# A change to a kernel

A Trainium2 kernel in Tile for eight cores. Each change is traced through the code before it is run; then its result is given, and at the end why.

## The inputs

From the reference program:

~~~python
kernel_name = 'mk_adaln_d1_jaxref_r8_c24b73'
~~~

The reference program's inputs, by name, type and shape, before any split over the cores:

~~~text
L0_attn_x: bfloat16 [4, 512, 256]
L0_attn_wq: bfloat16 [256, 256]
L0_attn_wk: bfloat16 [256, 256]
L0_attn_wv: bfloat16 [256, 256]
L0_attn_wo: bfloat16 [256, 256]
L0_ffn_gate_w: bfloat16 [32, 256]
L0_ffn_gate_up_proj: bfloat16 [32, 192, 256]
L0_ffn_down_proj: bfloat16 [32, 256, 96]
L0_ffn_shared_gate_w: bfloat16 [512, 256]
L0_ffn_shared_up_w: bfloat16 [512, 256]
L0_ffn_shared_down_w: bfloat16 [256, 512]
L0_ffn_shared_expert_gate_w: bfloat16 [1, 256]
L0_c: bfloat16 [4, 256]
L0_wmod: bfloat16 [256, 1536]
~~~

## The kernel

This version passes the check below.

~~~python
import concourse.bass as bass
import concourse.tile as tile
from concourse import mybir
from concourse.masks import make_identity
AF = mybir.ActivationFunctionType
ALU = mybir.AluOpType
AX = mybir.AxisListType
ET = mybir.EngineType
BF = mybir.dt.bfloat16
F32 = mybir.dt.float32
I32 = mybir.dt.int32
HEADROOM = 80.0
MAX_SPREAD = 148.0
FLAG_BITS = 0x3F7D70A4
EARLY = 3
GROUPS = [list(range(8))]
SIDES = ("left", "right")
def input_shard_spec():
    allc = ("core_a", "core_b", "hbm")
    return {
        "L0_attn_x": (("core_a", "core_b"), None, None),
        "L0_c": (("core_a", "core_b"), None),
        "L0_ffn_gate_up_proj": (allc, None, None),
        "L0_ffn_down_proj": (allc, None, None),
        "L0_ffn_shared_gate_w": (allc, None),
        "L0_ffn_shared_up_w": (allc, None),
        "L0_ffn_shared_down_w": (None, allc),
    }
def kernel(tc, ins, outs):
    nc = tc.nc
    x = ins["L0_attn_x"]
    wq, wk, wv, wo = (ins["L0_attn_w" + s] for s in "qkvo")
    gw = ins["L0_ffn_gate_w"]
    gu = ins["L0_ffn_gate_up_proj"]
    dn = ins["L0_ffn_down_proj"]
    sgw, suw, sdw = ins["L0_ffn_shared_gate_w"], ins["L0_ffn_shared_up_w"], ins["L0_ffn_shared_down_w"]
    segw = ins["L0_ffn_shared_expert_gate_w"]
    cin, wmod = ins["L0_c"], ins["L0_wmod"]
    out = outs[0]
    import contextlib
    with contextlib.ExitStack() as st:
        man = contextlib.ExitStack()
        man.enter_context(tc.manual_schedule(engines={ET.PE, ET.Activation, ET.DVE, ET.Pool}))
        cp = st.enter_context(tc.tile_pool(name="const", bufs=1))
        wp = st.enter_context(tc.tile_pool(name="work", bufs=2))
        pa = st.enter_context(tc.tile_pool(name="pacc", bufs=2, space=bass.MemoryType.PSUM))
        pt = st.enter_context(tc.tile_pool(name="ptp", bufs=2, space=bass.MemoryType.PSUM))
        pbx = [contextlib.ExitStack() for _ in range(2)]
        pbs = [pbx[i].enter_context(tc.tile_pool(name=f"pbig{i}", bufs=1, space=bass.MemoryType.PSUM, side=SIDES[i])) for i in range(2)]
        pms = [None, None]
        def to_moe(i):
            pbx[i].close()
            pms[i] = st.enter_context(tc.tile_pool(name=f"pmoe{i}", bufs=2, space=bass.MemoryType.PSUM, side=SIDES[i]))
        def big(i):
            return pbs[i % 2].tile([128, 1024], F32, name="big", tag="big")
        def acc():
            return pa.tile([128, 512], F32, name="acc", tag="acc")
        def tp(shape, dt):
            return pt.tile(shape, dt, name="tp", tag="tp")
        x_sb = cp.tile([128, 4, 256], BF, name="x_sb")
        xv = x[0].rearrange("(t p) d -> p t d", p=128)
        nc.sync.dma_start(out=x_sb[:, 0:2], in_=xv[:, 0:2])
        nc.scalar.dma_start(out=x_sb[:, 2:4], in_=xv[:, 2:4])
        w_sb = {nm: cp.tile([128, 2, 256], BF, name="w_sb_" + nm) for nm in "kqvo"}
        def wload(eng, nm, w):
            eng.dma_start(out=w_sb[nm][:], in_=w.rearrange("(b p) i -> p b i", p=128))
        cT = cp.tile([128, 2], BF, name="cT")
        nc.scalar.dma_start(out=cT[:], in_=cin[0].rearrange("(k p) -> p k", p=128))
        wload(nc.sync, "k", wk)
        wload(nc.scalar, "q", wq)
        wm = cp.tile([128, 2, 1536], BF, name="wm")
        wmv = wmod.rearrange("(k p) j -> p k j", p=128)
        gu_sb = cp.tile([128, 6, 256], BF, name="gu_sb")
        nc.sync.dma_start(out=wm[:, :, 0:512], in_=wmv[:, :, 0:512])
        nc.sync.dma_start(out=gu_sb[:], in_=gu.rearrange("e n d -> (e n) d").rearrange("(j p) d -> p j d", p=128))
        wload(nc.sync, "v", wv)
        dn_sb = cp.tile([128, 4, 2, 96], BF, name="dn_sb")
        nc.sync.dma_start(out=dn_sb[:].rearrange("p e b f -> p (e b) f"),
                          in_=dn.rearrange("e n d -> (e n) d").rearrange("(j p) d -> p j d", p=128))
        nc.sync.dma_start(out=wm[:, :, 512:1536], in_=wmv[:, :, 512:1536])
        sh_sb = cp.tile([128, 256], BF, name="sh_sb")
        nc.sync.dma_start(out=sh_sb[0:64], in_=sgw[:, :])
        nc.sync.dma_start(out=sh_sb[64:128], in_=suw[:, :])
        sd_sb = cp.tile([128, 2, 64], BF, name="sd_sb")
        nc.sync.dma_start(out=sd_sb[:], in_=sdw.rearrange("(b p) f -> p b f", p=128))
        gw_sb = cp.tile([33, 256], BF, name="gw_sb")
        nc.sync.dma_start(out=gw_sb[0:32], in_=gw[:, :])
        nc.sync.dma_start(out=gw_sb[32:33], in_=segw[:, :])
        wload(nc.sync, "o", wo)
        pid_sp = nc.sync.partition_id()
        own_sp = pid_sp % 2
        x_own = cp.tile([128, 2, 256], BF, name="x_own")
        nc.sync.dma_start(out=x_own[:], in_=x[0, bass.ds(own_sp * 256, 256), :].rearrange("(t p) d -> p t d", p=128))
        own_pe = nc.tensor.partition_id() % 2
        own_off = own_pe * 256
        wz = cp.tile([128, 512], BF, name="wz")
        ws = cp.tile([128, 1], F32, name="ws")
        wqT = cp.tile([128, 2, 16, 32], BF, name="wqT")
        wkT = cp.tile([128, 2, 16, 32], BF, name="wkT")
        identf = cp.tile([128, 128], F32, name="identf")
        ident = cp.tile([128, 128], BF, name="ident")
        mhalf = cp.tile([128, 4], F32, name="mhalf")
        ones16 = cp.tile([128, 1], F32, name="ones16")
        head = cp.tile([128, 1], F32, name="head")
        hmask = cp.tile([128, 4, 32], BF, name="hmask")
        bones = cp.tile([128, 80], F32, name="bones")
        bo4 = cp.tile([128, 4], F32, name="bo4")
        vaug = cp.tile([128, 4, 16, 17], BF, name="vaug")
        sel = cp.tile([128, 9, 128], BF, name="sel")
        modB = cp.tile([128, 6], F32, name="modB")
        gb = cp.tile([128, 256], F32, name="gb")
        gbr = cp.tile([128, 256], F32, name="gbr")
        gbm = cp.tile([128, 256], F32, name="gbm")
        gbn = cp.tile([128, 256], F32, name="gbn")
        screp = cp.tile([128, 2, 128], BF, name="screp")
        woT = cp.tile([128, 2, 256], BF, name="woT")
        gwf = cp.tile([128, 256], BF, name="gwf")
        cbs = [cp.tile([128, 128], BF, name=f"cb{t}") for t in range(2)]
        sdd = cp.tile([128, 2, 2, 64], BF, name="sdd")
        gwT = cp.tile([128, 2, 33], BF, name="gwT")
        gs_sb = cp.tile([128, 4, 4, 128], BF, name="gs_sb")
        ds_sb = cp.tile([128, 4, 256], BF, name="ds_sb")
        mv = cp.tile([128, 4, 2], F32, name="mv")
        h_tok = cp.tile([128, 4, 256], BF, name="h_tok")
        rstd = cp.tile([128, 4], F32, name="rstd")
        vcp, acp, gcp = nc.vector.tensor_copy, nc.scalar.copy, nc.gpsimd.tensor_copy
        def warm(n, cols=512):
            p = pt.tile([128, 512], F32, name="tp", tag="tp")
            for _ in range(n):
                nc.tensor.matmul(p[:, 0:cols], wz[:, 0:128], wz[:, 0:cols], start=True, stop=True)
        nc.vector.memset(wz[:], 0.0)
        nc.scalar.activation(ws[:], wz[:, 0:1], AF.Tanh)
        make_identity(nc, identf[:])
        nc.gpsimd.memset(mhalf[:], -0.5)
        nc.gpsimd.memset(bones[:], 0.0)
        nc.gpsimd.memset(hmask[:], 0.0)
        warm(6)
        nc.vector.memset(wkT[:], 0.0)
        nc.vector.memset(wqT[:], 0.0)
        qM = cp.tile([128, 2, 4, 4, 128], BF, name="qM")
        nc.gpsimd.memset(qM[:, 0, 2:4], 0.0)
        nc.gpsimd.memset(qM[:, 1], 0.0)
        bst = [cp.tile([128, 6], F32, name=f"bst{i}") for i in range(4)]
        def bn(i):
            nc.vector.bn_stats(bst[i][:], x_sb[:, i, :])
        def aggr(i):
            nc.vector.bn_aggr(mv[:, i, :], bst[i][:])
        def rs(i):
            nc.vector.tensor_scalar(rstd[:, i:i + 2], mv[:, i:i + 2, 1], 1e-5, None, op0=ALU.add)
            nc.gpsimd.tensor_tensor(rstd[:, i:i + 2], rstd[:, i:i + 2], mhalf[:, 0:2], op=ALU.pow)
        def norm(i):
            nc.vector.tensor_scalar(h_tok[:, i, :], x_sb[:, i, :], mv[:, i, 0:1], rstd[:, i:i + 1],
                                    op0=ALU.subtract, op1=ALU.mult)
        def wtr(nm, alloc=None):
            p = (alloc or tp)([128, 2, 256], BF)
            for k in range(2):
                for b in range(2):
                    nc.tensor.transpose(p[:, k, b * 128:(b + 1) * 128], w_sb[nm][:, b, k * 128:(k + 1) * 128], ident[:])
            return p
        def wev(p, dst, padded, engs):
            for k in range(2):
                if padded:
                    engs[k](dst[:, k, :, 0:16], p[:, k, :].rearrange("p (h d) -> p h d", d=16))
                else:
                    engs[k](dst[:, k, :], p[:, k, :])
        vcp(ident[:], identf[:])
        bn(0)
        bn(1)
        aggr(0)
        bn(2)
        aggr(1)
        rs(0)
        bn(3)
        aggr(2)
        aggr(3)
        rs(2)
        nc.vector.tensor_reduce(ones16[:], identf[:, 16:128:32], axis=AX.X, op=ALU.add)
        nc.vector.tensor_reduce(bo4[:], identf[:].rearrange("p (g r) -> p g r", g=4)[:, :, 0:16], axis=AX.X, op=ALU.add)
        nc.vector.tensor_scalar(head[:], ones16[:], HEADROOM, None, op0=ALU.mult)
        hc = cp.tile([128, 2], F32, name="hc")
        nc.vector.tensor_scalar(hc[:], cT[:], 0.5, None, op0=ALU.mult)
        thc = cp.tile([128, 2], F32, name="thc")
        nc.scalar.activation(thc[:], cT[:], AF.Tanh, scale=0.5)
        norm(0)
        norm(1)
        sc = cp.tile([128, 2], BF, name="sc")
        nc.vector.scalar_tensor_tensor(sc[:], thc[:], 1.0, hc[:], op0=ALU.add, op1=ALU.mult)
        wev(wtr("k"), wkT, True, (acp, acp))
        wev(wtr("q"), wqT, True, (acp, acp))
        norm(2)
        norm(3)
        modA = cp.tile([128, 4], F32, name="modA")
        pmA = tp([128, 4], F32)
        for q in range(2):
            for b in range(2):
                for k in range(2):
                    nc.tensor.matmul(pmA[:, 2 * q + b:2 * q + b + 1], wm[:, k, q * 256 + b * 128:q * 256 + b * 128 + 128],
                                     sc[:, k:k + 1], start=k == 0, stop=k == 1)
        vcp(modA[:, 0:2], pmA[:, 0:2])
        nc.vector.tensor_scalar(modA[:, 2:4], pmA[:, 2:4], 1.0, None, op0=ALU.add)
        vcp(hmask[:, :, 16], bo4[:])
        vcp(bones[:].rearrange("p (b r) -> p b r", r=20)[:, :, 0:4], bo4[:].unsqueeze(1).to_broadcast([128, 4, 4]))
        mine = [cp.tile([128, 3, 2, 128], BF, name=f"mine{k}") for k in range(2)]
        mine_d = cp.tile([128, 768], BF, name="mine_d")
        mine_s = cp.tile([128, 512], BF, name="mine_s")
        every = [cp.tile([128, 8, 768], BF, name=f"every{k}") for k in range(2)]
        every_d = cp.tile([128, 8, 768], BF, name="every_d")
        every_s = cp.tile([128, 8, 512], BF, name="every_s")
        def gutr(k):
            p = tp([128, 768], BF)[:] if k else pa.tile([128, 1024], BF, name="acc", tag="acc")[:, 0:768]
            for j in range(6):
                nc.tensor.transpose(p[:, j * 128:(j + 1) * 128], gu_sb[:, j, k * 128:(k + 1) * 128], ident[:])
            return p.rearrange("p (e g f c) -> p g f e c", e=4, g=2, f=3)
        def guev(p, k, g, cpy):
            cpy(mine[k][:, :, g, :].rearrange("p f (e c) -> p f e c", e=4), p[:, g])
        def spread(f, dst, src):
            with tc.collective(replica_groups=GROUPS, shared_outs=[dst[:]], sems=1, stream="w%d" % f) as cc:
                (recv,) = cc.sems
                inc = cc.remote_dma_broadcast_einops(dst[:], src, remote_sem=recv, repeat="R p f -> S p R f")
                cc.wait_inc(recv, inc, acquire=[dst[:]])
        hT = cp.tile([128, 2, 512], BF, name="hT")
        hb = [pbs[i].tile([128, 2048], BF, name="big", tag="big") for i in range(2)]
        hp = [hb[k][:, 0:512] for k in range(2)]
        def htr(i):
            for k in range(2):
                nc.tensor.transpose(hp[k][:, i * 128:(i + 1) * 128], h_tok[:, i, k * 128:(k + 1) * 128], ident[:])
        wvT = cp.tile([128, 2, 256], BF, name="wvT")
        dcp = cp.tile([128, 2, 3, 4, 32], BF, name="dcp")
        for i in range(4):
            htr(i)
        nc.vector.tensor_scalar(hT[:, 0, :], hp[0], modA[:, 2:3], modA[:, 0:1], op0=ALU.mult, op1=ALU.add)
        nc.scalar.activation(hT[:, 1, :], hp[1], AF.Identity, scale=modA[:, 3:4], bias=modA[:, 1:2])
        hold = {}
        pmS = cp.tile([128, 6], F32, name="pmS")
        def mod_a(qi):
            misc, q = hold["misc"], (3, 4, 2)[qi]
            for b in range(2):
                for k in range(2):
                    nc.tensor.matmul(misc[:, 2 * qi + b:2 * qi + b + 1], wm[:, k, q * 256 + b * 128:q * 256 + b * 128 + 128],
                                     sc[:, k:k + 1], start=k == 0, stop=k == 1)
        def mod_ev():
            vcp(pmS[:], hold["misc"][:, 0:6])
        def gwt_pe():
            for k in range(2):
                nc.tensor.matmul(hold["misc"][:, 64 + 33 * k:97 + 33 * k], gwf[:, k * 128:(k + 1) * 128], ident[:, 0:33], start=True, stop=True)
        def gwt_dve():
            vcp(gwT[:].rearrange("p k e -> p (k e)"), hold["misc"][:, 64:130])
        def gb_pe():
            p = hold["gb"] = acc()[:, 0:256]
            for k in range(2):
                nc.tensor.matmul(p, screp[:, k, :], wm[:, k, 1280:1536], start=k == 0, stop=k == 1)
        def gb_act():
            acp(gbr[:], hold["gb"])
        def mod_dve():
            sg = cp.tile([128, 2], F32, name="sga")
            mg = cp.tile([128, 2], F32, name="mga")
            src = pmS[:, 4:6]
            nc.vector.tensor_scalar(sg[:], src, 0.0, 2.0, op0=ALU.is_ge, op1=ALU.mult)
            nc.vector.tensor_scalar(mg[:], src, 0.25, None, op0=ALU.max)
            vcp(modB[:, 0:2], pmS[:, 0:2])
            nc.vector.scalar_tensor_tensor(mg[:], src, -1.0, mg[:], op0=ALU.mult, op1=ALU.max)
            nc.vector.tensor_scalar(modB[:, 2:4], pmS[:, 2:4], 1.0, None, op0=ALU.add)
            nc.vector.scalar_tensor_tensor(modB[:, 4:6], sg[:], -1.0, mg[:], op0=ALU.add, op1=ALU.mult)
            for b in range(2):
                nc.vector.tensor_scalar(w_sb["o"][:, b, :], w_sb["o"][:, b, :], modB[:, 4 + b:5 + b], None, op0=ALU.mult)
        nc.gpsimd.memset(vaug[:, :, :, 16:17], 1.0)
        kT = cp.tile([128, 4, 512], BF, name="kT")
        qT = cp.tile([128, 4, 256], BF, name="qT")
        kab = cp.tile([128, 4], F32, name="kab")
        ksum = cp.tile([128, 4], F32, name="ksum")
        qab = cp.tile([128, 4, 256], BF, name="qab")
        ubd = cp.tile([128, 4, 128], BF, name="ubd")
        def kproj(b, p):
            for k in range(2):
                nc.tensor.matmul(p, wkT[:, k, 4 * b:4 * b + 4, :].rearrange("p h d -> p (h d)"), hT[:, k, :], start=k == 0, stop=k == 1)
        def kevac(b, p, on_act):
            if on_act:
                nc.scalar.activation(kT[:, b, :], p, AF.Identity, bias=ones16[:], accum_out=ksum[:, b:b + 1])
            else:
                nc.vector.tensor_scalar(kT[:, b, :], p, ones16[:], 0.0, op0=ALU.add, op1=ALU.add, accum_out=ksum[:, b:b + 1])
        def kmax_r(b, eng=nc.vector):
            eng.tensor_reduce(kab[:, b:b + 1], kT[:, b, :], axis=AX.X, op=ALU.max, apply_absolute_value=True)
        def kmax_p(b, p):
            nc.vector.tensor_reduce(kab[:, b:b + 1], p, axis=AX.X, op=ALU.max, apply_absolute_value=True)
        def kmax_u(b):
            nc.vector.tensor_scalar(ubd[:, b, :], hmask[:].rearrange("p g r -> p (g r)"), kab[:, b:b + 1], -1.0, op0=ALU.mult, op1=ALU.mult)
        def kmax(b):
            kmax_r(b)
            kmax_u(b)
        pq = {}
        def qproj(b, slot):
            for k in range(2):
                nc.tensor.matmul(pq[b], wqT[:, k, 4 * b:4 * b + 4, :].rearrange("p h d -> p (h d)"),
                                 hT[:, k, bass.ds(own_off, 256)], start=slot == 0 and k == 0, stop=k == 1, skip_group_check=True)
        def qabs(b, src, n=1):
            nc.scalar.activation(qab[:, b:b + n, :].rearrange("p b q -> p (b q)"), src, AF.Abs)
        def bound(b):
            nc.tensor.matmul(pq[b], ubd[:, b, :], qab[:, b, :], start=False, stop=True, skip_group_check=True)
        def vproj(i2):
            p = tp([128, 2, 256], F32)
            for j in range(2):
                i = 2 * i2 + j
                for k in range(2):
                    nc.tensor.matmul(p[:, j, :], hT[:, k, i * 128:(i + 1) * 128], wvT[:, k, :], start=k == 0, stop=k == 1)
            return p
        def vevac(i2, p, cpy):
            cpy(vaug[:, 2 * i2:2 * i2 + 2, :, 0:16], p[:].rearrange("p t (h d) -> p t h d", d=16))
        units = [(t, b, gp) for t in range(2) for b in range(4) for gp in range(2)]
        sbuf = {}
        pv = {}
        def masked(u):
            return u >= 4
        def qmask(t, b, cpy=gcp, gs=range(4)):
            for g in gs:
                cpy(qM[32 * g:32 * g + 32, t, b, g, :], qT[32 * g:32 * g + 32, b, t * 128:(t + 1) * 128])
        def scores(u, s):
            t, b, gp = units[u]
            for kt in range(4):
                if masked(u):
                    nc.tensor.matmul(s[:, kt * 256:(kt + 1) * 256], kT[:, b, kt * 128:(kt + 1) * 128],
                                     qM[:, t, b, 2 * gp:2 * gp + 2, :].rearrange("p g q -> p (g q)"), start=True, stop=True)
                    continue
                for j in range(2):
                    g = 2 * gp + j
                    nc.tensor.matmul(s[:, j * 512 + kt * 128:j * 512 + (kt + 1) * 128],
                                     kT[32 * g:32 * g + 32, b, kt * 128:(kt + 1) * 128],
                                     qT[32 * g:32 * g + 32, b, t * 128:(t + 1) * 128], start=True, stop=True)
        def weigh(u, s, pr):
            nc.scalar.activation(pr[:], s[:], AF.Exp)
        def values(u, pr):
            t, b, gp = units[u]
            for j in range(2):
                h = 4 * b + 2 * gp + j
                for kt in range(4):
                    o = kt * 256 + j * 128 if masked(u) else j * 512 + kt * 128
                    nc.tensor.matmul(pv[t][:, h * 17:h * 17 + 17], pr[:, o:o + 128], vaug[:, kt, h, :], start=kt == 0, stop=kt == 3)
        prs = {}
        def expo(u):
            prs[u] = wp.tile([128, 1024], BF, name="pr", bufs=10)
            weigh(u, sbuf[u], prs[u])
        def snext(u, busy=0):
            sbuf[u] = big(u)
            if busy:
                nc.tensor.matmul(sbuf[u][:, 0:busy], wz[:, 0:128], wz[:, 0:busy], start=True, stop=True)
            scores(u, sbuf[u])
        def dum(t):
            if t not in pv:
                pv[t] = acc()
            for _ in range(2):
                nc.tensor.matmul(pv[t][:, 272:512], wz[:, 0:128], wz[:, 0:240], start=True, stop=True)
        def val(u):
            if units[u][0] not in pv:
                pv[units[u][0]] = acc()
            values(u, prs[u])
        def unit(u):
            expo(u)
            if u + 2 < len(units):
                snext(u + 2)
            val(u)
        def qevac(b, on_act=False):
            if on_act:
                nc.scalar.activation(qT[:, b, :], pq[b], AF.Identity, bias=head[:])
            else:
                nc.vector.tensor_scalar(qT[:, b, :], pq[b], head[:], None, op0=ALU.add)
        bonesv = bones[:, 0:64].rearrange("p (b h) -> p b h", h=16)
        kbd = cp.tile([128, 4, 128], BF, name="kbd")
        kmean = cp.tile([128, 4], F32, name="kmean")
        nmx = cp.tile([128, 1], F32, name="nmx")
        bnd = cp.tile([1, 1], F32, name="bnd")
        def check_a(part):
            if part == 0:
                nc.vector.tensor_scalar(kmean[:], ksum[:], 0.0, None, op0=ALU.max)
                nc.vector.scalar_tensor_tensor(kmean[:], ksum[:], -1.0, kmean[:], op0=ALU.mult, op1=ALU.max)
            else:
                nc.vector.scalar_tensor_tensor(kmean[:], kmean[:], 1.0 / 512.0, kab[:], op0=ALU.mult, op1=ALU.add)
                nc.vector.scalar_tensor_tensor(kbd[:, :, 0:16], bonesv, 1.0 / MAX_SPREAD, kmean[:].unsqueeze(2).to_broadcast([128, 4, 16]), op0=ALU.mult, op1=ALU.mult)
        def check_b():
            pc = hold["misc"]
            for b in range(4):
                nc.tensor.matmul(pc[:, 256:512], kbd[:, b], qab[:, b, :], start=b == 0, stop=b == 3)
        def check_m():
            nc.vector.tensor_reduce(nmx[:], hold["misc"][:, 256:512], axis=AX.X, op=ALU.max)
        def check_c():
            nc.tensor.matmul(hold["misc"][:, 16:32], nmx[:].to_broadcast([128, 128]), identf[:, 0:16], start=True, stop=True)
        def check_d():
            nc.vector.tensor_reduce(bnd[:], hold["misc"][0:1, 16:32], axis=AX.X, op=ALU.max)
        def rest_a_pe():
            pd = hold["pd"] = tp([128, 768], BF)
            for f in range(3):
                for b in range(2):
                    nc.tensor.transpose(pd[:, f * 256 + b * 128:f * 256 + (b + 1) * 128], dcp[:, b, f].rearrange("p e c -> p (e c)"), ident[:])
        def rest_a_dve():
            vcp(mine_d[:], hold["pd"][:])
        def rest_b_pe():
            ps = hold["ps"] = tp([128, 512], BF)
            for k in range(2):
                nc.tensor.transpose(ps[:, k * 128:(k + 1) * 128], sh_sb[:, k * 128:(k + 1) * 128], ident[:])
            for b in range(2):
                nc.tensor.transpose(ps[:, 256 + b * 128:256 + (b + 1) * 128], sdd[:, b].rearrange("p a f -> p (a f)"), ident[:])
        def rest_b_dve():
            vcp(mine_s[:], hold["ps"][:])
        def wo_pe():
            hold["wo"] = wtr("o")
        def wo_dve():
            wev(hold["wo"], woT, False, (vcp, vcp))
        def gate_b():
            nc.gpsimd.tensor_scalar(gbn[:], gbr[:], 0.0, -0.5, op0=ALU.is_ge, op1=ALU.add)
            nc.gpsimd.tensor_tensor(gbm[:], gbr[:], gbn[:], op=ALU.mult)
            nc.gpsimd.tensor_scalar(gbm[:], gbm[:], 0.125, 4.0, op0=ALU.max, op1=ALU.mult)
        def gate_c():
            nc.gpsimd.tensor_tensor(gb[:], gbm[:], gbn[:], op=ALU.mult)
        ds_g = cp.tile([128, 4, 256], BF, name="ds_g")
        def gated(gi):
            f, half = gi // 2, gi % 2
            w = every_d[:, half * 4:half * 4 + 4, f * 256:f * 256 + 256] if gi < 6 else ds_sb[:]
            nc.gpsimd.tensor_tensor(w if gi < 6 else ds_g[:], w, gb[:].unsqueeze(1).to_broadcast([128, 4, 256]), op=ALU.mult)
        for b in range(2):
            gcp(dcp[:, b], dn_sb[:, :, b, :].rearrange("p e (f c) -> p f e c", f=3))
        nc.gpsimd.memset(gwf[:], 0.0)
        nc.gpsimd.memset(sel[:], 0.0)
        gcp(gwf[0:33], gw_sb[:])
        for a in range(2):
            gcp(sdd[:, :, a, :], sd_sb[:])
        for t in range(2):
            nc.gpsimd.memset(cbs[t][:], 0.0)
        nc.gpsimd.memset(kbd[:], 0.0)
        gcp(screp[:], sc[:].unsqueeze(2).to_broadcast([128, 2, 128]))
        def kp(b):
            pk = tp([128, 512], F32)
            kproj(b, pk[:])
            return pk
        gp0 = gutr(0)
        pk0 = kp(0)
        q0 = acc()
        pq[0] = q0[:, 0:256]
        qproj(0, 0)
        for g in range(2):
            guev(gp0, 0, g, vcp)
        spread(0, every[0], mine[0][:].rearrange("p f g c -> p (f g c)"))
        kmax_p(0, pk0[:])
        qabs(0, pq[0])
        kmax_u(0)
        kevac(0, pk0[:], True)
        pk1 = kp(1)
        kmax_p(1, pk1[:])
        q1 = acc()
        pq[1] = q1[:, 0:256]
        qproj(1, 0)
        bound(0)
        pk2 = kp(2)
        qevac(0)
        kmax_u(1)
        qabs(1, pq[1])
        kevac(1, pk1[:], True)
        snext(0)
        snext(1)
        bound(1)
        pwv = wtr("v")
        q2 = acc()
        pq[2], pq[3] = q2[:, 0:256], q2[:, 256:512]
        qproj(2, 0)
        qproj(3, 1)
        kevac(2, pk2[:], False)
        expo(0)
        qevac(1)
        kmax_r(2)
        kmax_u(2)
        wev(pwv, wvT, False, (vcp, vcp))
        qabs(2, q2[:], 2)
        pk3 = kp(3)
        snext(2)
        bound(2)
        pv0_ = vproj(0)
        qevac(2)
        qmask(0, 2)
        qmask(1, 0)
        kevac(3, pk3[:], False)
        kmax_r(3)
        kmax_u(3)
        check_a(0)
        check_a(1)
        expo(1)
        snext(3)
        expo(2)
        vevac(0, pv0_, acp)
        pv1_ = vproj(1)
        hold["misc"] = acc()
        snext(4)
        bound(3)
        qevac(3)
        qmask(0, 3, vcp, (0, 1))
        qmask(0, 3, gcp, (2, 3))
        for b in range(1, 4):
            qmask(1, b)
        for qi in range(3):
            mod_a(qi)
        gwt_pe()
        expo(3)
        snext(5)
        check_b()
        check_m()
        expo(4)
        snext(6)
        gp1 = gutr(1)
        check_c()
        vevac(1, pv1_, vcp)
        check_d()
        expo(5)
        for g in range(2):
            guev(gp1, 1, g, vcp)
        spread(3, every[1], mine[1][:].rearrange("p f g c -> p (f g c)"))
        snext(7)
        expo(6)
        for u in range(2):
            val(u)
        fl = nc.values_load(bnd[0:1, 0:1].bitcast(I32), engines=[ET.PE, ET.DVE, ET.Activation], skip_runtime_bounds_check_because="bits of a float >= 0, only compared")
        for u in range(2, EARLY):
            val(u)
        nmz = cp.tile([128, 2, 4, 4, 32], BF, name="nmz")
        keep = cp.tile([128, 1], F32, name="keep")
        with tc.If(fl > FLAG_BITS), nc.allow_low_precision(reason="the row max may be rounded to bf16"):
            nc.vector.memset(nmz[:], 0.0)
            nc.vector.tensor_scalar(keep[:], ones16[:], -1.0, 1.0, op0=ALU.mult, op1=ALU.add)
            for t in range(2):
                for b in range(4):
                    for g in range(4):
                        s = sbuf[6 + g // 2][:, 512 * (g % 2):512 * (g % 2) + 512]
                        nc.tensor.matmul(s, qT[32 * g:32 * g + 16, b, t * 128:(t + 1) * 128], kT[32 * g:32 * g + 16, b, :], start=True, stop=True)
                        nc.vector.tensor_reduce(nmz[:, t, b, g, 16:17], s, axis=AX.X, op=ALU.max, negate=True)
            for t in range(2):
                for b in range(4):
                    s = sbuf[6 + b % 2][:, 0:128]
                    nc.tensor.matmul(s, nmz[:, t, b].rearrange("p g r -> p (g r)"), ident[:], start=True, stop=True)
                    nc.vector.scalar_tensor_tensor(qT[:, b, t * 128:(t + 1) * 128], qT[:, b, t * 128:(t + 1) * 128], keep[:], s,
                                                   op0=ALU.mult, op1=ALU.add)
            for t in range(2):
                for b in range(4):
                    if t or b > 1:
                        qmask(t, b, vcp)
            for u in range(7):
                scores(u, sbuf[6 + u % 2])
                weigh(u, sbuf[6 + u % 2], prs[u])
            for u in range(EARLY):
                values(u, prs[u])
            scores(7, sbuf[7])
        gcp(sel[0:32, 0:8].rearrange("p r (e f) -> p (r e) f", f=32), ident[0:32, 0:32].unsqueeze(2).to_broadcast([32, 32, 32]))
        nc.gpsimd.memset(sel[32:33, 8], 1.0)
        esv = every_s[:].rearrange("p (s a) f -> p s a f", a=2)
        def relayout():
            for a in range(2):
                gcp(gs_sb[:, :, :, 64 * a:64 * a + 64], esv[:, :, a, 0:256].rearrange("p s (c f) -> p s c f", f=64))
            for a in range(2):
                gcp(ds_sb[64 * a:64 * a + 64], esv[64 * a:64 * a + 64, :, a, 256:512])
        x1 = [cp.tile([128, 256], F32, name=f"x1_{t}") for t in range(2)]
        state = [{}, {}]
        def wtile(t, shape, dt, nm):
            state[t][nm] = wp.tile(shape, dt, name=nm)
            return state[t][nm]
        def pvv(t):
            return pv[t][:, 0:272].rearrange("p (h d) -> p h d", d=17)
        def dve0r(t):
            rz = wtile(t, [128, 16, 1], F32, "rz")
            nc.vector.reciprocal(rz[:], pvv(t)[:, :, 16:17])
        def dve0m(t):
            at = wtile(t, [128, 16, 16], BF, "at")
            nc.vector.tensor_tensor(at[:], pvv(t)[:, :, 0:16], state[t]["rz"][:].to_broadcast([128, 16, 16]), op=ALU.mult)
        def dve0(t):
            dve0r(t)
            dve0m(t)
        def pe0(t):
            p = state[t]["p"] = pa.tile([128, 2, 128], BF, name="acc", tag="acc") if t else tp([128, 2, 128], BF)
            for k in range(2):
                nc.tensor.transpose(p[:, k, :], state[t]["at"][:].rearrange("p h d -> p (h d)")[:, k * 128:(k + 1) * 128], ident[:])
        def dve1(t):
            vcp(wtile(t, [128, 2, 128], BF, "atT")[:], state[t]["p"][:])
        def pe1(t):
            p = state[t]["p"] = tp([128, 256], F32)
            for k in range(2):
                nc.tensor.matmul(p[:], state[t]["atT"][:, k, :], woT[:, k, :], start=k == 0, stop=k == 1)
        def dve2(t):
            nc.vector.tensor_tensor(x1[t][:], state[t]["p"][:], x_own[:, t, :], op=ALU.add)
            b6 = wtile(t, [128, 6], F32, "b6")
            mv2 = wtile(t, [128, 2], F32, "mv2")
            nc.vector.bn_stats(b6[:], x1[t][:])
            nc.vector.bn_aggr(mv2[:], b6[:])
            rs2 = wtile(t, [128, 1], F32, "rs2")
            nc.vector.tensor_scalar(rs2[:], mv2[:, 1:2], 1e-5, None, op0=ALU.add)
            nc.gpsimd.tensor_tensor(rs2[:], rs2[:], mhalf[:, 0:1], op=ALU.pow)
        def dve3(t):
            h2 = wtile(t, [128, 256], F32, "h2")
            nc.vector.tensor_scalar(h2[:], x1[t][:], state[t]["mv2"][:, 0:1], state[t]["rs2"][:], op0=ALU.subtract, op1=ALU.mult)
        def pe3(t):
            p = state[t]["p"] = tp([128, 2, 128], F32)
            for k in range(2):
                nc.tensor.transpose(p[:, k, :], state[t]["h2"][:, k * 128:(k + 1) * 128], identf[:])
        def dve4(t):
            p = state[t]["p"]
            h2T = wtile(t, [128, 2, 128], BF, "h2T")
            h2L = wtile(t, [128, 2, 128], BF, "h2L")
            h2Tf = wtile(t, [128, 2, 128], F32, "h2Tf")
            for k in range(2):
                if t:
                    nc.scalar.activation(h2Tf[:, k, :], p[:, k, :], AF.Identity, scale=modB[:, 2 + k:3 + k], bias=modB[:, k:k + 1])
                else:
                    nc.vector.tensor_scalar(h2Tf[:, k, :], p[:, k, :], modB[:, 2 + k:3 + k], modB[:, k:k + 1], op0=ALU.mult, op1=ALU.add)
            (acp if t else vcp)(h2T[:], h2Tf[:])
        def dve4l(t):
            nc.vector.tensor_tensor(state[t]["h2L"][:], state[t]["h2Tf"][:], state[t]["h2T"][:], op=ALU.subtract)
        def pe4h(t):
            pl = state[t]["p5"] = tp([128, 33], F32)
            for k in range(2):
                nc.tensor.matmul(pl[:], state[t]["h2T"][:, k, :], gwT[:, k, :], start=k == 0, stop=False)
        def pe4l(t):
            for k in range(2):
                nc.tensor.matmul(state[t]["p5"][:], state[t]["h2L"][:, k, :], gwT[:, k, :], start=False, stop=k == 1)
        def pe4(t):
            pe4h(t)
            pe4l(t)
        def dve5a(t):
            pl = state[t]["p5"]
            m8 = wtile(t, [128, 8], F32, "m8")
            nc.vector.max(m8[:], pl[:, 0:32])
            nm = wtile(t, [128, 1], F32, "nm")
            nc.vector.tensor_scalar(nm[:], m8[:, 0:1], -0.5 if t else -1.0, None, op0=ALU.mult)
        def soft(t, part):
            st_ = state[t]
            pl, m8, nm = st_["p5"], st_["m8"], st_["nm"]
            if part == 0:
                ex = wtile(t, [128, 32], F32, "ex")
                z = wtile(t, [128, 1], F32, "z")
                tg = wtile(t, [128, 1], F32, "tg")
                if t:
                    nc.scalar.activation(ex[:], pl[:, 0:32], AF.Tanh, scale=0.5, bias=nm[:])
                else:
                    nc.scalar.activation(ex[:], pl[:, 0:32], AF.Exp, bias=nm[:], accum_out=z[:])
                nc.scalar.activation(tg[:], pl[:, 32:33], AF.Tanh, scale=0.5)
                if t:
                    dn1 = wtile(t, [128, 32], F32, "dn1")
                    nc.vector.tensor_scalar(dn1[:], ex[:], -1.0, 1.0, op0=ALU.mult, op1=ALU.add)
            elif part == 1 and t:
                nc.vector.reciprocal(st_["dn1"][:], st_["dn1"][:])
            elif part == 2 and t:
                nc.vector.scalar_tensor_tensor(st_["ex"][:], st_["ex"][:], 1.0, st_["dn1"][:], op0=ALU.add, op1=ALU.mult, accum_out=st_["z"][:])
            elif part == 3:
                em = wtile(t, [128, 32], F32, "em")
                s4 = wtile(t, [128, 1], F32, "s4")
                nc.vector.scalar_tensor_tensor(em[:], pl[:, 0:32], m8[:, 3:4], st_["ex"][:], op0=ALU.is_ge, op1=ALU.mult, accum_out=s4[:])
                cb = state[t]["cb"] = cbs[t]
                nc.vector.tensor_scalar(cb[:, 32:33], st_["tg"][:], 1.0, 0.5, op0=ALU.add, op1=ALU.mult)
            elif part == 4:
                den = wtile(t, [128, 1], F32, "den")
                nc.vector.tensor_scalar(den[:], st_["z"][:], 1e-20, st_["s4"][:], op0=ALU.mult, op1=ALU.add)
            elif part == 5:
                nc.vector.reciprocal(st_["den"][:], st_["den"][:])
            elif part == 6:
                nc.vector.tensor_scalar(st_["cb"][:, 0:32], st_["em"][:], st_["den"][:], None, op0=ALU.mult)
        def dve5b(t):
            for part in range(7):
                soft(t, part)
        def pe5(t):
            p = state[t]["p"] = tp([128, 128], BF)
            nc.tensor.transpose(p[:], state[t]["cb"][:], ident[:])
        def dve6(t):
            vcp(wtile(t, [128, 128], BF, "cbT")[:], state[t]["p"][:])
        def w_pe(t, c):
            if "wt" not in state[t]:
                wtile(t, [128, 9, 128], BF, "wt")
            r0, n = 4 * c, (4, 4, 1)[c]
            p = state[t]["wp", c] = tp([128, n, 128], F32)
            for r in range(n):
                nc.tensor.matmul(p[:, r, :], sel[:, r0 + r, :], state[t]["cbT"][:], start=True, stop=True)
        def w_ev(t, c):
            r0, n = 4 * c, (4, 4, 1)[c]
            acp(state[t]["wt"][:, r0:r0 + n, :], state[t]["wp", c][:])
        gus, hhs = {}, {}
        y = {}
        def gate_up(t, gi, gs=(0, 1)):
            f, half = gi // 2, gi % 2
            h2T = state[t]["h2T"]
            for g in gs:
                s = gus[t, gi, g] = pms[G.index((t, gi)) % 2].tile([128, 512], F32, name="gu", tag="gu")
                for r4 in range(4):
                    for k in range(2):
                        if gi < 6:
                            lw = every[k][:, half * 4 + r4, f * 256 + g * 128:f * 256 + (g + 1) * 128]
                        else:
                            lw = gs_sb[:, r4, 2 * k + g, :]
                        nc.tensor.matmul(s[:, r4 * 128:(r4 + 1) * 128], lw, h2T[:, k, :], start=k == 0, stop=k == 1)
        aas, bbs = {}, {}
        def silu(t, gi):
            aas[t, gi] = wp.tile([128, 512], BF, name="aa", bufs=3)
            nc.scalar.activation(aas[t, gi][:], gus[t, gi, 0][:], AF.Silu)
        def glu_b(t, gi):
            bbs[t, gi] = wp.tile([128, 512], BF, name="bb", bufs=3)
            nc.vector.tensor_tensor(bbs[t, gi][:], aas[t, gi][:], gus[t, gi, 1][:], op=ALU.mult)
        def glu_h(t, gi):
            half = gi % 2
            wt = state[t]["wt"]
            hh = wp.tile([128, 4, 128], BF, name="hh", bufs=3)
            wsl = wt[:, half * 4:half * 4 + 4, :] if gi < 6 else wt[:, 8:9, :].to_broadcast([128, 4, 128])
            nc.vector.tensor_tensor(hh[:], bbs[t, gi][:].rearrange("p (r q) -> p r q", r=4), wsl, op=ALU.mult)
            hhs[t, gi] = hh
        def glu_aw(t, gi):
            aw = aas[t, gi, 1] = wp.tile([128, 4, 128], BF, name="aw", bufs=1)
            nc.vector.tensor_tensor(aw[:], aas[t, gi][:].rearrange("p (r q) -> p r q", r=4),
                                    state[t]["wt"][:, 8:9, :].to_broadcast([128, 4, 128]), op=ALU.mult)
        def glu_hw(t, gi):
            aw = aas[t, gi, 1]
            hh = hhs[t, gi] = wp.tile([128, 4, 128], BF, name="hh", bufs=3)
            for r in range(2):
                nc.vector.tensor_tensor(hh[:, 2 * r:2 * r + 2, :], aw[:, 2 * r:2 * r + 2, :],
                                        gus[t, gi, 1][:, 256 * r:256 * r + 256].rearrange("p (r q) -> p r q", r=2), op=ALU.mult)
        def down(t, gi):
            f, half = gi // 2, gi % 2
            def rw(r4, lo, hi):
                return every_d[:, half * 4 + r4, f * 256 + lo:f * 256 + hi] if gi < 6 else (ds_g if t else ds_sb)[:, r4, lo:hi]
            if t and gi > 2:
                if gi == 3:
                    y["h"] = [acc(), tp([128, 512], F32)]
                for c in range(2):
                    for r4 in range(4):
                        nc.tensor.matmul(y["h"][c][:, 0:128], hhs[t, gi][:, r4, :], rw(r4, c * 128, c * 128 + 128),
                                         start=(gi == 3 and r4 == 0), stop=(gi == 6 and r4 == 3))
                return
            if t not in y:
                y[t] = acc()
            for r4 in range(4):
                nc.tensor.matmul(y[t][:, 0:256], hhs[t, gi][:, r4, :], rw(r4, 0, 256),
                                 start=(gi == 0 and r4 == 0), stop=(gi == (2 if t else 6) and r4 == 3))
        outv = out.rearrange("b s d -> (b s) d").rearrange("(r a p) d -> a p r d", r=8, a=2, p=128)
        def accum(t):
            yo = wp.tile([128, 256], F32, name="yo")
            nc.vector.tensor_tensor(yo[:], y[t][:, 0:256], gb[:], op=ALU.mult)
            return yo
        def share(om, oe, parts):
            n = 128 // parts
            sl = [slice(c * n, c * n + n) for c in range(parts)]
            with tc.collective(replica_groups=GROUPS, shared_outs=[oe[v] for v in sl], sems=parts, stream="o%d" % parts) as cc:
                incs = [cc.remote_dma_broadcast_einops(oe[v], om[v], remote_sem=r, repeat="R p f -> S p R f")
                        for v, r in zip(sl, cc.sems)]
                for v, r, inc in zip(sl, cc.sems, incs):
                    cc.wait_inc(r, inc, acquire=[oe[v]])
        om = [cp.tile([128, 256], BF, name=f"om{t}") for t in range(2)]
        oe = [cp.tile([128, 8, 256], BF, name=f"oe{t}") for t in range(2)]
        def finish0():
            nc.gpsimd.tensor_tensor(om[0][:], accum(0)[:], x1[0][:], op=ALU.add)
            share(om[0], oe[0], 1)
            for r0, r1 in ((0, 3), (3, 6), (6, 8)):
                nc.sync.dma_start(out=outv[0][:, r0:r1], in_=oe[0][:, r0:r1])
        def partial():
            nc.gpsimd.tensor_tensor(x1[1][:], accum(1)[:], x1[1][:], op=ALU.add)
        def finish1():
            cs = [slice(c * 128, c * 128 + 128) for c in range(2)]
            for c in range(2):
                nc.vector.tensor_tensor(om[1][:, cs[c]], y["h"][c][:, 0:128], x1[1][:, cs[c]], op=ALU.add)
            share(om[1], oe[1], 4)
            for c in range(4):
                (nc.sync, nc.scalar)[c % 2].dma_start(out=outv[1][32 * c:32 * c + 32], in_=oe[1][32 * c:32 * c + 32])
        def run(t, *fs):
            for f in fs:
                f(t)
        snext(8)
        expo(7)
        mod_ev()
        gwt_dve()
        mod_dve()
        for u in range(EARLY, 6):
            val(u)
        snext(9)
        expo(8)
        val(6)
        val(7)
        wo_pe()
        snext(10)
        expo(9)
        dve0(0)
        wo_dve()
        run(0, pe0, dve1)
        snext(11)
        expo(10)
        run(0, pe1)
        run(0, dve2)
        val(8)
        snext(12)
        expo(11)
        val(9)
        rest_a_pe()
        rest_a_dve()
        spread(1, every_d, mine_d[:])
        run(0, dve3)
        snext(13)
        expo(12)
        val(10)
        snext(14)
        expo(13)
        run(0, pe3, dve4, dve4l)
        val(11)
        snext(15)
        expo(14)
        G = [(t, g) for t in range(2) for g in range(7)]
        to_moe(0)
        val(12)
        val(13)
        expo(15)
        to_moe(1)
        val(14)
        gate_up(0, 0, (0,))
        run(0, pe4, dve5a)
        dve5b(0)
        gate_up(0, 0, (1,))
        gate_up(0, 1)
        gb_pe()
        val(15)
        silu(0, 0)
        silu(0, 1)
        run(1, dve0r)
        run(0, pe5, dve6)
        rest_b_pe()
        w_pe(0, 0)
        w_ev(0, 0)
        gb_act()
        glu_b(0, 0)
        rest_b_dve()
        spread(2, every_s, mine_s[:])
        gate_b()
        gate_up(0, 2)
        silu(0, 2)
        w_pe(0, 1)
        w_ev(0, 1)
        run(1, dve0m)
        run(1, pe0)
        glu_h(0, 0)
        N = len(G)
        for i, (t, g) in enumerate(G):
            nx = G[i + 2] if i + 2 < N else None
            if i == 0:
                gate_up(0, 3, (0,))
                down(t, g)
            elif i == 1:
                gate_up(0, 3, (1,))
            elif i == 6:
                gate_up(*nx)
                down(t, g)
                run(1, pe5, dve6)
                gate_up(*G[i + 3], (0,))
            elif i == 7:
                gate_up(*nx, (1,))
                gate_up(*G[i + 3], (0,))
            elif i == 8:
                gate_up(*nx, (1,))
            elif i == 4:
                gate_up(*nx)
                run(1, pe4)
            elif i == N - 3:
                gate_up(*nx, (1,))
            elif nx:
                gate_up(*nx)
            if nx and i != N - 3 and i:
                silu(*nx)
            if i == 0:
                w_pe(0, 2)
                w_ev(0, 2)
            if i == N - 4:
                gate_up(*G[N - 1], (0,))
                silu(*G[N - 1])
            if i + 1 == N - 1:
                glu_aw(*G[i + 1])
                glu_hw(*G[i + 1])
            elif i + 1 < N:
                if i != 1:
                    glu_b(*G[i + 1])
                if i == 0:
                    run(1, dve1, pe1)
                if i == 3:
                    run(1, dve4l)
                if i == 4:
                    run(1, dve5a)
                if i == 5:
                    soft(1, 3)
                    soft(1, 4)
                if i == N - 4:
                    partial()
                if i == 6:
                    w_pe(1, 0)
                    w_ev(1, 0)
                glu_h(*G[i + 1])
            if i == 1:
                run(1, dve3)
            if i == 4:
                for part in range(3):
                    soft(1, part)
            if i == 7:
                finish0()
            if i == 5:
                soft(1, 5)
                soft(1, 6)
            if i == 0:
                glu_b(0, 2)
                run(1, dve2)
            if i != 6 and i:
                down(t, g)
            if i == 2:
                run(1, pe3, dve4)
            if i in (3, 4, 5):
                gated(i)
            if i == 8:
                gated(6)
            if i == 1:
                relayout()
                gate_c()
            if i == 6 or i == 8:
                w_pe(1, i // 2 - 2)
                w_ev(1, i // 2 - 2)
            if i == N - 1:
                finish1()
        man.close()
~~~

## The check

Each version is built for the chip and then run in the instruction-level simulator with its race detector on. The run must end, and the outputs must be finite and agree with the reference within bounds. A version can fail by a data race, a semaphore race, a deadlock, NaN or inf, wrong values, a read of memory that it has not written, or a refusal by the build. The simulator fills memory that was never written with NaN and refuses most reads of bytes that still belong to an earlier tile. Tile gives a tile its slot at its first write; tiles of one tag take their slots in the order in which the code first writes them, while other ready work may be reordered; a deadlock over slots is found when the kernel is built.

## Change 1, to the kernel above

~~~diff
--- before.py
+++ after.py
@@ -303,8 +303,8 @@
                 for k in range(2):
                     nc.tensor.matmul(p[:, j, :], hT[:, k, i * 128:(i + 1) * 128], wvT[:, k, :], start=k == 0, stop=k == 1)
             return p
-        def vevac(i2, p, cpy):
-            cpy(vaug[:, 2 * i2:2 * i2 + 2, :, 0:16], p[:].rearrange("p t (h d) -> p t h d", d=16))
+        def vevac(i2, p, cpy, j0=0, j1=2):
+            cpy(vaug[:, 2 * i2 + j0:2 * i2 + j1, :, 0:16], p[:, j0:j1].rearrange("p t (h d) -> p t h d", d=16))
         units = [(t, b, gp) for t in range(2) for b in range(4) for gp in range(2)]
         sbuf = {}
         pv = {}
@@ -498,12 +498,14 @@
         expo(3)
         snext(5)
         check_b()
+        vevac(1, pv1_, vcp, 0, 1)
         check_m()
+        vevac(1, pv1_, vcp, 1, 2)
         expo(4)
         snext(6)
         gp1 = gutr(1)
+        val(0)
         check_c()
-        vevac(1, pv1_, vcp)
         check_d()
         expo(5)
         for g in range(2):
@@ -511,7 +513,7 @@
         spread(3, every[1], mine[1][:].rearrange("p f g c -> p (f g c)"))
         snext(7)
         expo(6)
-        for u in range(2):
+        for u in range(1, 2):
             val(u)
         fl = nc.values_load(bnd[0:1, 0:1].bitcast(I32), engines=[ET.PE, ET.DVE, ET.Activation], skip_runtime_bounds_check_because="bits of a float >= 0, only compared")
         for u in range(2, EARLY):
~~~

### Trace

1. Hunks in order.
 - Hunk 1: `vevac` gains `j0=0, j1=2`. The destination becomes `vaug[:, 2*i2+j0:2*i2+j1, :, 0:16]`, the source `p[:, j0:j1]` of a tp-tag PSUM tile.
 - Hunk 2: `vevac(1, pv1_, vcp)` becomes two DVE copies, one before and one after `check_m()`. `val(0)` lands on PE between `gutr(1)` and `check_c()`, so `pv[0] = acc()` is first written there.
 - Hunk 3: `range(2)` becomes `range(1, 2)`, so only `val(1)` stays there.

2. Shapes of the split copy. `pv1_` is `[128, 2, 256]` F32. `p[:, 0:1]` is [128,1,256] and rearranges to [128,1,16,16]; `vaug[:, 2:3, :, 0:16]` is [128,1,16,16]. The second call gives `p[:, 1:2]` and `vaug[:, 3:4, :, 0:16]`. Together they cover token tiles 2 and 3 exactly once. `vevac(0, pv0_, acp)` with defaults covers 0:2, as its old text did. The source is PSUM and the destination SBUF bf16, which the Trainium skill's PSUM page permits for VectorE.

3. Could the first half read the bank while PE writes its second half? `vproj(1)` fills j=0 and j=1 of one 2 KiB bank. On PE, `bound(3)` follows `vproj(1)`. On DVE, `qevac(3)` precedes the first half copy and reads what `bound(3)` wrote. The PSUM page says matmuls complete in program order, so both halves have landed by then. Tile also orders two engines in one bank. No overlap remains.

4. Does `val(0)` read vaug before it is complete? `values` for u=0 has t=0, b=0, gp=0, so h is 0 then 1, with kt 0..3, reading `vaug[:, kt, h, :]`, 17 columns. kt 0 and 1 come from `vevac(0, pv0_, acp)`, issued before `expo(3)`. kt 2 is the copy before `check_m()`, kt 3 the copy after it. Column 16 is `nc.gpsimd.memset(vaug[:, :, :, 16:17], 1.0)`. Every writer stands above `val(0)` in the code, so Tile records RAW edges to all four. Had `val(0)` been put above the second half, kt 3 would have been unwritten; it is below.

5. The probabilities: `prs[0]` is written by `expo(0)`, far above. Unit 0 is unmasked, so both scores and values use `j*512 + kt*128`; the offsets agree. The tag pr has ten slots, and `prs[0]` is still in use until at least the If block, as before.

6. Slots of tag acc, two of them. First writes run: gp0, q0, q1, q2, misc, then pv[0]. misc is first written by `mod_a(0)`, ahead of `val(0)`, so the sequence is unaltered. pv[0] needs q2's slot while misc lives on to `gwt_dve`. The last readers of q2 are `qabs(2, q2[:], 2)`, `qevac(2)` and `qevac(3)`; its last writer is `bound(3)`. All stand above `val(0)` and wait on nothing below it. The slot frees.

7. Slots of tag tp, two: pv0_, pv1_, gp1. `gutr(1)` can take the slot freed by `vevac(0, pv0_, acp)`; releasing pv1_ sooner only loosens this.

8. Is there a cycle between PE and DVE? PE runs check_b, snext(6), gutr(1), val(0), check_c. DVE runs half A, check_m, half B, check_d. check_m waits on check_b; half B follows check_m; val(0) waits on half B; check_c waits on check_m; check_d waits on check_c. Each edge points at something earlier. `snext(6)` waits on `expo(4)`, whose input came from `snext(4)`. `vproj(1)` precedes check_b on PE, so half A has its data. The graph is acyclic.

9. Accumulation flags. `val(0)` writes pv[0] columns 0:17 with start at kt=0, stop at kt=3, then 17:34. Each group finishes before the next start, and a start clears only bits. `check_c` between unit 0 and unit 1 writes misc, another bank, so no open group in pv[0] is disturbed. `check_d` still reads misc columns 16:32 after `check_c`.

10. Later consumers. `range(1, 2)` runs val(1) only; `if units[u][0] not in pv` keeps the pv[0] tile. Every unit 0..15 is still evaluated once outside the If. Within the If, `values(u, prs[u])` for u in 0..2 rewrites columns 0:102 with fresh starts, after all three early units, as needed.

11. Weighing up: the riskiest new access is `val(0)` reading `vaug[:, 3]`. It is closed by `vevac(1, pv1_, vcp, 1, 2)` standing above it, on a DVE queue that waits for nothing later on PE. No fault was found; the forecast is a pass.

Verdict before the run: it passes the check (chance of passing: 95 in 100).

### Result

The version passed the check.

## Why change 1 passed

A near version read memory that it had not written, or went out of bounds:

~~~text
concourse.bass_interp.WorkerFailure: Worker process crashed during simulation: 1 (exit code 1), 2 (exit code 1), 3 (exit code 1), 4 (exit code 1), 5 (exit code 1), 6 (exit code 1), 7 (exit code 1), 8 (exit code 1)
Worker 1 raised RuntimeError: Attempt to read data for sbuf tensor vaug_160 (id: 31) accessed memory that's partially uninitialized
(The other workers' errors are in this exception's `raised`, and on stderr.)
~~~

From that version to this one:

~~~diff
--- before.py
+++ after.py
@@ -304,6 +304,6 @@
                     nc.tensor.matmul(p[:, j, :], hT[:, k, i * 128:(i + 1) * 128], wvT[:, k, :], start=k == 0, stop=k == 1)
             return p
-        def vevac(i2, p, cpy):
-            cpy(vaug[:, 2 * i2:2 * i2 + 2, :, 0:16], p[:].rearrange("p t (h d) -> p t h d", d=16))
+        def vevac(i2, p, cpy, j0=0, j1=2):
+            cpy(vaug[:, 2 * i2 + j0:2 * i2 + j1, :, 0:16], p[:, j0:j1].rearrange("p t (h d) -> p t h d", d=16))
         units = [(t, b, gp) for t in range(2) for b in range(4) for gp in range(2)]
         sbuf = {}
@@ -499,5 +499,7 @@
         snext(5)
         check_b()
+        vevac(1, pv1_, vcp, 0, 1)
         check_m()
+        vevac(1, pv1_, vcp, 1, 2)
         expo(4)
         snext(6)
@@ -505,5 +507,4 @@
         val(0)
         check_c()
-        vevac(1, pv1_, vcp)
         check_d()
         expo(5)
~~~

The move most likely to break is `val(0)` going above the place where `vevac(1, pv1_, vcp)` stood. In `values`, the loop `for kt in range(4)` reads `vaug[:, kt, h, :]`, so unit 0 already needs token tiles 2 and 3, whose columns 0 to 15 come only from `pv1_`. Tile derives a read-after-write edge only from a write that the code has already issued; a copy written below the read gives none.

In this version `vevac(1, pv1_, vcp, 0, 1)` fills `vaug[:, 2:3]` and `vevac(1, pv1_, vcp, 1, 2)` fills `vaug[:, 3:4]`, both above `val(0)`. With tiles 0 and 1 from `vevac(0, pv0_, acp)` and column 16 from the gpsimd memset, every byte is written and ordered before the read.

The near version also has `val(0)` before `check_c()`, but keeps `vevac(1, pv1_, vcp)` after it. Its message, "sbuf tensor vaug_160 ... partially uninitialized", names the buffer but not the instruction. The reader is likely unit 0's matmul at kt = 2: column 16 is written by the memset, columns 0 to 15 are not. Moving and splitting that copy is all that separates the two versions.

On a chip. No chip run of this version is shown, and a pass in the simulator leaves that open.

The trace in hindsight. The forecast was right. Step 4 decided it, by listing a writer above `val(0)` for each kt; its remark on kt 3 is the near version's fault in part, since there kt 2 was unwritten too.

Step 5 holds: the If block both rewrites and rereads `prs[0]`, and with the pr tag's ten bufs the first write to need that slot is `expo(10)`, after the If.

Step 6 holds too: `gutr(0)` takes its tile from acc, while `pmA` and the pk tiles use tp, so the list "gp0, q0, q1, q2, misc, then pv[0]" is complete. No step of the trace was found false.

The pass settles the acc-slot and PE/DVE cycle doubts for the build and simulator.

To carry over. When a matmul group is moved earlier in a Tile kernel, list every slice its inner loop reads and check that the code issues a write of each one above the new place, because a write issued later gives the read no edge.
